# A change to a kernel

A Trainium2 kernel in raw Bass. Each change is traced through the code before it is run; then its result is given, and at the end why.

## The inputs

From the reference program:

~~~python
kernel_name = 'mk_adaln_d1_jaxref_r4_a59ed6'
~~~

The reference program's inputs, by name, type and shape:

~~~text
L0_attn_x: float32 [1, 2048, 1024]
L0_attn_A_log: float32 [1024, 16]
L0_attn_D: float32 [1024]
L0_attn_x_proj_w: float32 [64, 1024]
L0_attn_dt_proj_w: float32 [1024, 32]
L0_attn_dt_proj_b: float32 [1024]
L0_ffn_gate_w: float32 [2752, 1024]
L0_ffn_up_w: float32 [2752, 1024]
L0_ffn_down_w: float32 [1024, 2752]
L0_ffn_gate_a: float32 [16, 1024]
L0_ffn_gate_b: float32 [2752, 16]
L0_ffn_up_a: float32 [16, 1024]
L0_ffn_up_b: float32 [2752, 16]
L0_ffn_down_a: float32 [16, 2752]
L0_ffn_down_b: float32 [1024, 16]
L0_c: float32 [1, 1024]
L0_wmod: float32 [1024, 6144]
~~~

## The kernel

This version passes the check below. Parts that the changes do not touch are left out, as marked.

~~~python
from contextlib import ExitStack
import concourse.bass as bass
from concourse import mybir
ALU = mybir.AluOpType
ACT = mybir.ActivationFunctionType
F32 = mybir.dt.float32
F32R = mybir.dt.float32r
P = 128
D = 1024
ND = D // P
TOKENS = 2048
T = 512
CHUNKS = TOKENS // T
NS = 16
RANK = 32
HID = 2752
NH = -(-HID // P)
LORA = 16
LORA_AT = HID % P
EPS = 1e-5
PAIRS = ND // 2
GROUPS = NS * PAIRS
LOG1P = [0.9999999403953552, -0.4999949336051941, 0.3331909477710724, -0.24842961132526398,
         0.19105929136276245, -0.13663087785243988, 0.07822412997484207, -0.029504142701625824,
         0.005232425406575203]
MOD_ORDER = [1, 0, 2, 3, 4, 5]
CA, SA, GA, SB, CB, GB = range(6)
MOD_SLOTS = 16
PARTS = [(0, 8), (8, 15), (15, NH)]
PART_MAX = 8
UNITS = [("lora_a", 0, 0)]
for part, (k0, k1) in enumerate(PARTS):
# ... lines 33 to 35 left out
NU = len(UNITS)
GU_COLS = (ND + 1) * P
LA_COLS = 2 * 2 * LORA
TD_COLS = LORA_AT + LORA
SLOT = GU_COLS
RAW_SLOTS, HI_SLOTS = 2, 3
AHEAD_SPLIT, AHEAD_LOAD = 2, 4
assert NU % RAW_SLOTS == 0 and NU % HI_SLOTS == 0 and NU % 2 == 0
def unit_at(*unit):
    return UNITS.index(unit)
def unit_cols(u):
    kind, part, _ = UNITS[u % NU]
    n = PARTS[part][1] - PARTS[part][0]
    return {"lora_a": ND * LA_COLS, "gate": GU_COLS, "up": GU_COLS, "lora_down": n * TD_COLS, "down": n * P}[kind]
PIECES = [(("sums", 0), 1), (("center", 0), 6), (("scale", 0), 9), (("project", 0), 7)]
PIECES += [(("dt", i), 13) for i in range(PAIRS)]
PIECES += [(("group", g), 3.6) for g in range(GROUPS)]
PIECES += [(("sums", 1), 1), (("center", 1), 6), (("scale", 1), 9)]
SCAN_UNITS = 68
def scan_at():
    total = sum(w for _, w in PIECES)
    at, done = [[] for _ in range(NU)], 0.0
    for piece, w in PIECES:
        at[min(NU - 1, int(done / total * SCAN_UNITS))].append(piece)
        done += w
    return at
SCAN_AT = scan_at()
def build(nc, x_c, mod_w, cT, ident, x_proj, dt_proj, dt_bias, a_log, d_vec, w_la, w_gu, w_td, w_dn, out_c):
    acc_dram = nc.dram_tensor("acc_scratch", (CHUNKS, P, ND, T), F32, kind="Internal").ap()
    with ExitStack() as ctx:
        def sb(name, shape, dt=F32, to=ctx):
            return to.enter_context(nc.sbuf_tensor(name, shape, dt))
        def sem(name):
            return ctx.enter_context(nc.semaphore(name))
        y = sb("y", [P, ND, T])
        hb = sb("hb", [P, ND, T])
        dtb = sb("dtb", [P, ND, T])
        ring = sb("ring", [P, 3, 2, T])
# ... lines 74 to 97 left out
        xhi = sb("xhi", [P, ND, T], F32R)
        xlo = sb("xlo", [P, ND, T], F32R)
        hhi = sb("hhi", [P, PART_MAX, T], F32R)
        hlo = sb("hlo", [P, PART_MAX, T], F32R)
        FP = ctx.enter_context(nc.psum_tensor("FP", [P, 2, T], F32))
        DA = ctx.enter_context(nc.psum_tensor("DA", [P, 2, T], F32))
        BB = ctx.enter_context(nc.psum_tensor("BB", [P, 2, T], F32))
        CC = ctx.enter_context(nc.psum_tensor("CC", [P, 2, T], F32))
# ... lines 106 to 110 left out
        pe_sums, pe_xp, pe_dt, pe_bc = sem("sums_ready"), sem("xproj_ready"), sem("dt_raw_ready"), sem("bc_ready")
        pe_unit, pe_mod = sem("unit_done"), sem("mod_ready")
        a_step, a_sq, a_seed, a_h = sem("scalar_step"), sem("squares_ready"), sem("rsqrt_seed_ready"), sem("h_ready")
        a_h2, a_xs, a_sp = sem("h2_hi_ready"), sem("xs_rounded"), sem("softplus_parts_ready")
# ... lines 115 to 117 left out
        v_const, v_step, v_mod = sem("vector_const_ready"), sem("vector_step"), sem("mod_vectors_ready")
        v_center, v_norm, v_xs, v_yinit = sem("centered"), sem("normed"), sem("xs_split"), sem("y_started")
# ... lines 120 to 122 left out
        g_lo, g_add, g_hlo, g_h2 = sem("weight_lo_ready"), sem("y_added"), sem("hidden_lo_ready"), sem("h2_lo_ready")
        N_CONST = 7 * 16
        N_HID = NH + 1
        tmp = [ring[:, 0, 0, :], ring[:, 0, 1, :], ring[:, 1, 0, :], ring[:, 1, 1, :]]
        def pair(t, q):
            return t[:, 2 * q:2 * q + 2, :]
        def over_pair(bank):
            return bank.unsqueeze(1).to_broadcast([P, 2, T])
        def used_by(c, n):
            return c * NU + n + 1
        def done_by(c, n):
            return c * NU + n + 1
        def split_by(c, n):
            return c * NH + n + 1
        def stored_by(c, n):
            return (c * 12 + n + 1) * 16
        def modc(which, i):
            return mod[:, which, i:i + 1]
        def down_seq(part, m):
            return m % 2, part * (ND // 2) + m // 2
        block = ctx.enter_context(nc.Block())
        @block.sync
        def _(sp):
            def load_raw(c, u):
                kind, part, j = UNITS[u % NU]
                k0, k1 = PARTS[part]
                src = {"lora_a": lambda: w_la, "gate": lambda: w_gu[j, 0], "up": lambda: w_gu[j, 1],
                       "lora_down": lambda: w_td[:, k0:k1, :], "down": lambda: w_dn[j, :, k0:k1, :]}[kind]()
                dst = raw[:, u % RAW_SLOTS, 0:unit_cols(u)]
                if len(src.shape) == 3:
                    dst = dst.rearrange("p (k m) -> p k m", k=k1 - k0)
                if c is not None:
                    sp.wait_ge(a_hi, c * NU + u - 1)
                    sp.wait_ge(g_lo, c * NU + u - 1)
                sp.dma_start(dst, src).then_inc(d_raw[u % RAW_SLOTS], 16)
            def store_x2(c):
                sp.wait_ge(g_add, (c + 1) * GROUPS)
                sp.dma_start(acc_dram[c], y[:, :, :]).then_inc(d_x2, 16)
            def load_x(c):
                sp.wait_ge(d_x2, c * 16)
                sp.wait_ge(v_center, 16 * c)
                sp.dma_start(y[:, :, :], x_c[c]).then_inc(d_x, 16)
            def load_part(c, part, m):
# ... lines 166 to 177 left out
            def store_part(c, part, m):
                s, _ = down_seq(part, m)
                to = out_c if part == 2 else acc_dram
                sp.wait_ge(v_used, used_by(c, unit_at("down", part, m) + 1))
                sp.dma_start(to[c, :, m, :], pout[:, s, :]).then_inc(d_pout[s], 16)
# ... lines 183 to 223 left out
        def _(pe):
            def sums(c, k, of, bank):
                for i in range(ND):
                    last = nc.tensor.matmul(bank, ones[:, :], of[:, i, :], start=(i == 0), stop=(i == ND - 1))
                last.then_inc(pe_sums, 1)
            def scan_piece(c, kind, n):
                if kind == "sums":
                    if n == 0:
                        pe.wait_ge(d_x, (c + 1) * 16)
                    else:
                        pe.wait_ge(g_add, (c + 1) * GROUPS)
                        pe.wait_ge(v_hc, (c + 1) * GROUPS)
                    sums(c, n, y, BB[:, 0, :])
                elif kind == "scale":
                    pe.wait_ge(a_sq, 8 * c + 4 * n + 4)
                    sums(c, n, dtb, BB[:, 1, :])
                elif kind == "project":
                    pe.wait_ge(a_h, c + 1)
                    for i in range(ND):
                        last = nc.tensor.matmul(CC[:, 0, :], xpw[:, i, :], hb[:, i, :], start=(i == 0), stop=(i == ND - 1))
                    last.then_inc(pe_xp, 1)
                elif kind == "dt":
                    pe.wait_ge(a_xs, c + 1)
                    pe.wait_ge(a_sp, c * PAIRS + n)
                    for a in range(2):
                        i = 2 * n + a
                        last = nc.tensor.matmul(DA[:, a, :], dtw[:, i * P:(i + 1) * P], xdt[:, :], start=True, stop=True)
                    last.then_inc(pe_dt, 1)
                elif kind == "group" and n % PAIRS == 0:
                    s = n // PAIRS
                    if s == 0:
                        pe.wait_ge(v_xs, c + 1)
                    elif s >= 2:
                        pe.wait_ge(v_hc, c * GROUPS + PAIRS * (s - 1))
                    for bank, row in ((BB, RANK + s), (CC, RANK + NS + s)):
                        last = nc.tensor.matmul(bank[:, s % 2, :], sel[:, row:row + 1].to_broadcast([P, P]), xs[:, :],
                                                start=True, stop=True)
                    last.then_inc(pe_bc, 1)
            def products(out, pairs):
                n = len(pairs)
                for k, ((w_hi, w_lo), (x_hi, x_lo)) in enumerate(pairs):
                    for e, (w, x) in enumerate(((w_hi, x_hi), (w_hi, x_lo), (w_lo, x_hi))):
                        last = nc.tensor.matmul(out, w, x, start=(k == 0 and e == 0), stop=(k == n - 1 and e == 2))
                return last
            def unit(c, u):
                kind, part, j = UNITS[u]
                s, bank = u % HI_SLOTS, FP[:, u % 2, :]
                hi, lo = whi[:, s, :], wlo[:, s, :]
                k0, k1 = PARTS[part]
                pe.wait_ge(g_lo, c * NU + u + 1)
                pe.wait_ge(v_used, used_by(c, max(0, u - 1)))
                if kind == "lora_a":
                    pe.wait_ge(a_h2, c + 1)
                    pe.wait_ge(g_h2, c + 1)
                    last = products(FP[0:LA_COLS, u % 2, :], [
                        ((hi[:, k * LA_COLS:(k + 1) * LA_COLS], lo[:, k * LA_COLS:(k + 1) * LA_COLS]),
                         (xhi[:, k, :], xlo[:, k, :])) for k in range(ND)])
                elif kind in ("gate", "up"):
                    for k in range(ND):
                        at = slice(k * P, (k + 1) * P)
# ... lines 284 to 286 left out
                    if j == 0:
                        pe.wait_ge(v_used, used_by(c, 1))
                    nc.tensor.matmul(bank, lo[0:LA_COLS // 2, ND * P:], ts[0:LA_COLS // 2, :], start=False, stop=False)
                    last = nc.tensor.matmul(bank, hi[0:LA_COLS, ND * P:], ts[:, :], start=False, stop=True)
                else:
                    w = TD_COLS if kind == "lora_down" else P
                    n = k1 - k0
                    if kind == "lora_down":
                        pe.wait_ge(g_hlo, split_by(c, k1))
                    elif j == 0 and part == 2:
                        n -= 1
# ... lines 298 to 302 left out
                    else:
                        for k, ((w_hi, w_lo), (x_hi, x_lo)) in enumerate(pairs):
                            if k == n:
                                pe.wait_ge(v_hlo, c + 1)
                            for e, (a, b) in enumerate(((w_hi, x_hi), (w_hi, x_lo), (w_lo, x_hi))):
                                last = nc.tensor.matmul(out, a, b, start=(k == 0 and e == 0), stop=(k == n and e == 2))
                last.then_inc(pe_unit, 1)
            def mods(a, b):
                for n in range(a, b):
                    pe.wait_ge(d_modw[n % MOD_SLOTS], (n // MOD_SLOTS + 1) * 16)
                    col = FP[:, n // (3 * ND), n % (3 * ND):n % (3 * ND) + 1]
                    for k in range(ND):
                        last = nc.tensor.matmul(col, modw[:, n % MOD_SLOTS, k, :], vec[:, 3, k:k + 1],
                                                start=(k == 0), stop=(k == ND - 1))
                    last.then_inc(pe_mod, 1)
            pe.sem_inc(pe_unit, 1)
            pe.wait_ge(v_const, 2)
            pe.wait_ge(d_const, N_CONST)
            pe.wait_ge(a_const, 3)
            for kind, n in [p for p, _ in PIECES]:
                if (kind, n) == ("project", 0):
                    mods(0, 3 * ND)
                if (kind, n) == ("group", 2 * PAIRS):
                    mods(3 * ND, 6 * ND)
                scan_piece(0, kind, n)
            pe.wait_ge(v_mod, 2)
            with pe.Fori(0, CHUNKS - 1) as c:
                for u in range(NU):
# ... lines 331 to 334 left out
                unit(CHUNKS - 1, u)
        @block.scalar
        def _(act):
            PER = 2 * 2 + PAIRS + 1
            def scan_piece(c, kind, n):
                if kind == "center":
                    for q in range(PAIRS):
                        act.wait_ge(v_center, (2 * c + n) * 8 + 2 * q + 2)
                        nc.scalar.activation(pair(dtb, q), pair(hb, q), ACT.Square).then_inc(a_sq, 1)
                elif kind == "scale":
                    at = c * PER + (2 + PAIRS) * n
                    act.wait_ge(pe_sums, 4 * c + 2 * n + 2)
                    nc.scalar.activation(tmp[0], BB[:, 1, :], ACT.Ln, scale=1.0 / D, bias=epsc[:, :]).then_inc(a_step, 1)
                    act.wait_ge(a_step, at + 1)
                    nc.scalar.activation(tmp[1], tmp[0], ACT.Exp, scale=-0.5).then_inc(a_step, 1)
                    act.wait_ge(a_step, at + 2)
                    nc.scalar.activation(tmp[2], tmp[1], ACT.Square).then_inc(a_seed, 1)
                    if n == 0:
                        if isinstance(c, int) and c == 0:
                            act.wait_ge(v_mod, 1)
                        for i in range(ND):
                            if i % 2 == 0:
                                act.wait_ge(v_norm, 8 * c + i // 2 + 1)
                            last = nc.scalar.activation(hb[:, i, :], hb[:, i, :], ACT.Identity, scale=modc(CA, i), bias=modc(SA, i))
                        last.then_inc(a_h, 1)
                    else:
                        if isinstance(c, int) and c == 0:
                            act.wait_ge(v_mod, 2)
                        else:
                            act.wait_ge(pe_unit, done_by(c - 1, LAST_UP + 1))
                        for i in range(ND):
                            if i % 2 == 0:
                                act.wait_ge(v_norm, 8 * c + 4 + i // 2 + 1)
                            last = nc.scalar.activation(xhi[:, i, :], hb[:, i, :], ACT.Identity, scale=modc(CB, i), bias=modc(SB, i))
                        last.then_inc(a_step, 1)
                        act.wait_ge(a_step, at + 3)
                        for i in range(ND):
                            last = nc.scalar.activation(hb[:, i, :], hb[:, i, :], ACT.Identity, scale=modc(CB, i), bias=modc(SB, i))
                        last.then_inc(a_h2, 1)
                elif kind == "project":
                    act.wait_ge(pe_xp, c + 1)
                    if not (isinstance(c, int) and c == 0):
                        act.wait_ge(pe_bc, c * NS)
                        act.wait_ge(pe_dt, c * PAIRS)
                    nc.scalar.activation(xs[:, :], CC[:, 0, :], ACT.Copy)
                    nc.scalar.activation(xdt[:, :], CC[0:RANK, 0, :], ACT.Copy).then_inc(a_xs, 1)
                elif kind == "dt":
                    act.wait_ge(pe_dt, c * PAIRS + n + 1)
                    if n >= 2:
                        act.wait_ge(v_dt, c * PAIRS + n - 1)
                    for a in range(2):
                        i = 2 * n + a
                        nc.scalar.activation(ring[:, n % 2, a, :], DA[:, a, :], ACT.Abs, bias=vec[:, 0, i:i + 1])
                        e = nc.scalar.activation(dtb[:, i, :], DA[:, a, :], ACT.Relu, bias=vec[:, 0, i:i + 1])
                    e.then_inc(a_step, 1)
                    act.wait_ge(a_step, c * PER + 2 + n + 1)
                    nc.scalar.activation(ring[:, n % 2, :, :], ring[:, n % 2, :, :], ACT.Exp, scale=-1.0).then_inc(a_sp, 1)
                elif kind == "group":
                    s, q = divmod(n, PAIRS)
                    if s == 0:
                        act.wait_ge(v_dt, c * PAIRS + q + 1)
                    for a in range(2):
                        i = 2 * q + a
                        act.wait_ge(v_scan[a], c * GROUPS + n)
                        nc.scalar.activation(DA[:, a, :], dtb[:, i, :], ACT.Exp,
                                             scale=aneg[:, i * NS + s:i * NS + s + 1]).then_inc(a_da[a], 1)
            def split_hi(c, u, first=False):
                s, r, w = u % HI_SLOTS, u % RAW_SLOTS, unit_cols(u)
                act.wait_ge(d_raw[r], 16 * (c * (NU // RAW_SLOTS) + u // RAW_SLOTS + 1))
                if not first:
                    act.wait_ge(pe_unit, done_by(c, max(0, u - HI_SLOTS + 1)))
                nc.scalar.activation(whi[:, s, 0:w], raw[:, r, 0:w], ACT.Copy).then_inc(a_hi, 1)
            def before(c, u):
                kind, part, j = UNITS[u - 1]
                bank = (u - 1) % 2
                if kind == "lora_a":
                    act.wait_ge(pe_unit, done_by(c, u))
                    nc.scalar.activation(ts[:, :], FP[0:LA_COLS, bank, :], ACT.Copy).then_inc(a_ls, 1)
                elif kind == "gate":
                    act.wait_ge(pe_unit, done_by(c, u))
                    act.wait_ge(g_hlo, split_by(c, max(0, j - 1)))
                    nc.scalar.activation(hid[:, j % 2, :], FP[:, bank, :], ACT.Tanh, scale=0.5).then_inc(a_th, 1)
            def after(c, u):
                kind, part, j = UNITS[u - 1]
                if kind == "up":
                    act.wait_ge(v_used, used_by(c, u))
                    nc.scalar.activation(hhi[:, j - PARTS[part][0], :], hid[:, j % 2, :], ACT.Copy).then_inc(a_hh, 1)
                elif kind == "lora_down" and part == 2:
                    act.wait_ge(v_used, used_by(c, u))
                    at = slice(LORA_AT, LORA_AT + LORA)
                    nc.scalar.activation(hhi[at, NH - 1 - PARTS[2][0], :], hid[at, NH % 2, :], ACT.Copy).then_inc(a_hh, 1)
            act.wait_ge(d_const, N_CONST)
            act.wait_ge(v_const, 1)
            nc.scalar.activation(small[:, 0, :], vec[:, 2, :], ACT.Tanh, scale=0.5).then_inc(a_const, 1)
            nc.scalar.activation(aneg[:, :], aneg[:, :], ACT.Exp).then_inc(a_const, 1)
            nc.scalar.activation(sel[:, :], identf[:, :], ACT.Copy).then_inc(a_const, 1)
            for kind, n in [p for p, _ in PIECES]:
                scan_piece(0, kind, n)
                if (kind, n) == ("group", 3 * PAIRS):
                    for u in range(AHEAD_SPLIT):
                        split_hi(0, u, first=True)
            with act.Fori(0, CHUNKS - 1) as c:
                for u in range(NU):
# ... lines 438 to 452 left out
        def _(dve):
            PER = 2 * 3 + PAIRS * (len(LOG1P) + 1)
            V = nc.vector
            def dbx(c, g):
                s, q = divmod(g, PAIRS)
                if q == 0:
                    dve.wait_ge(pe_bc, c * NS + s + 1)
                if g >= 3:
                    dve.wait_ge(g_add, c * GROUPS + g - 2)
                V.tensor_tensor(ring[:, g % 3, :, :], pair(hb, q), over_pair(BB[:, s % 2, :]), ALU.mult).then_inc(v_dbx, 1)
            def scan_piece(c, kind, n):
                if kind == "center":
                    dve.wait_ge(pe_sums, 4 * c + 2 * n + 1)
                    if n == 0 and not (isinstance(c, int) and c == 0):
                        dve.wait_ge(g_h2, c)
                    for q in range(PAIRS):
                        V.scalar_tensor_tensor(out=pair(hb, q), in0=over_pair(BB[:, 0, :]), scalar=-1.0 / D,
                                               in1=pair(y, q), op0=ALU.mult, op1=ALU.add).then_inc(v_center, 2)
                elif kind == "scale":
                    at = c * PER + (3 + PAIRS * (len(LOG1P) + 1)) * n
                    dve.wait_ge(a_seed, 2 * c + n + 1)
                    V.tensor_scalar(tmp[3], BB[:, 1, :], 1.0 / D, EPS, ALU.mult, ALU.add).then_inc(v_step, 1)
                    dve.wait_ge(v_step, at + 1)
                    V.scalar_tensor_tensor(out=tmp[3], in0=tmp[3], scalar=-0.5, in1=tmp[2], op0=ALU.mult, op1=ALU.mult).then_inc(v_step, 1)
                    dve.wait_ge(v_step, at + 2)
                    V.scalar_tensor_tensor(out=tmp[0], in0=tmp[3], scalar=1.5, in1=tmp[1], op0=ALU.add, op1=ALU.mult).then_inc(v_step, 1)
                    dve.wait_ge(v_step, at + 3)
                    for q in range(PAIRS):
                        V.tensor_tensor(pair(hb, q), pair(hb, q), over_pair(tmp[0]), ALU.mult).then_inc(v_norm, 1)
                elif kind == "project":
                    dve.wait_ge(a_h, c + 1)
                    for i in range(ND):
                        last = V.scalar_tensor_tensor(out=y[:, i, :], in0=hb[:, i, :], scalar=gad[:, i:i + 1], in1=y[:, i, :],
                                                      op0=ALU.mult, op1=ALU.add)
                    last.then_inc(v_yinit, 1)
                    dve.wait_ge(a_xs, c + 1)
                    V.tensor_tensor(xs[64:128, :], CC[64:128, 0, :], xs[64:128, :].bitcast(F32), ALU.subtract).then_inc(v_xs, 1)
                elif kind == "dt":
                    at = c * PER + 3 + n * (len(LOG1P) + 1)
                    dve.wait_ge(a_sp, c * PAIRS + n + 1)
                    e, poly = ring[:, n % 2, :, :], ring[:, 2, :, :]
                    V.tensor_scalar(poly, e, LOG1P[-1], None, ALU.mult).then_inc(v_step, 1)
                    for k, coefficient in enumerate(LOG1P[-2::-1]):
                        dve.wait_ge(v_step, at + k + 1)
                        V.scalar_tensor_tensor(out=poly, in0=poly, scalar=coefficient, in1=e, op0=ALU.add, op1=ALU.mult).then_inc(v_step, 1)
                    dve.wait_ge(v_step, at + len(LOG1P))
                    V.tensor_tensor(pair(dtb, n), pair(dtb, n), poly, ALU.add).then_inc(v_step, 1)
                    dve.wait_ge(v_step, at + len(LOG1P) + 1)
                    if n == 0:
                        dve.wait_ge(v_yinit, c + 1)
                    for i in (2 * n, 2 * n + 1):
                        last = V.scalar_tensor_tensor(out=hb[:, i, :], in0=dtb[:, i, :], scalar=modc(GA, i), in1=hb[:, i, :],
                                                      op0=ALU.mult, op1=ALU.mult)
                    last.then_inc(v_dt, 1)
                elif kind == "group":
                    s, q = divmod(n, PAIRS)
                    if n == 0:
                        dve.wait_ge(v_dt, (c + 1) * PAIRS)
                        dbx(c, 0)
                    buf = ring[:, n % 3, :, :]
                    dve.wait_ge(v_dbx, c * GROUPS + n + 1)
                    for a in range(2):
                        i = 2 * q + a
                        dve.wait_ge(a_da[a], c * GROUPS + n + 1)
                        initial = 0.0 if isinstance(c, int) and c == 0 else hst[:, s * ND + i:s * ND + i + 1]
                        V.tensor_tensor_scan(buf[:, a, :], DA[:, a, :], buf[:, a, :], initial, ALU.mult, ALU.add).then_inc(v_scan[a], 1)
                    if n + 1 < GROUPS:
                        dbx(c, n + 1)
                    for a in range(2):
                        dve.wait_ge(v_scan[a], c * GROUPS + n + 1)
                    V.tensor_copy(hst[:, s * ND + 2 * q:s * ND + 2 * q + 2], buf[:, :, T - 1]).then_inc(v_save, 1)
                    dve.wait_ge(v_save, c * GROUPS + n + 1)
                    V.tensor_tensor(buf, buf, over_pair(CC[:, s % 2, :]), ALU.mult).then_inc(v_hc, 1)
            def used(c, u):
                kind, part, j = UNITS[u - 1]
                bank = (u - 1) % 2
                h = hid[:, j % 2, :]
                if kind == "lora_a":
                    dve.wait_ge(a_ls, c + 1)
                    V.tensor_tensor(ts[32:64, :], FP[32:64, bank, :], ts[32:64, :].bitcast(F32), ALU.subtract).then_inc(v_used, 1)
                elif kind == "gate":
                    dve.wait_ge(a_th, c * NH + j + 1)
                    V.scalar_tensor_tensor(out=h, in0=h, scalar=1.0, in1=FP[:, bank, :], op0=ALU.add, op1=ALU.mult).then_inc(v_used, 1)
                elif kind == "up":
                    dve.wait_ge(pe_unit, done_by(c, u))
                    dve.wait_ge(v_used, used_by(c, u - 1))
                    V.scalar_tensor_tensor(out=h, in0=h, scalar=0.5, in1=FP[:, bank, :], op0=ALU.mult, op1=ALU.mult).then_inc(v_used, 1)
                elif kind == "lora_down":
                    at = slice(LORA_AT, LORA_AT + LORA)
                    dve.wait_ge(pe_unit, done_by(c, u))
                    if part == 0:
                        V.tensor_copy(tda[at, :], FP[at, bank, :]).then_inc(v_used, 1)
                    elif part == 1:
                        V.tensor_tensor(tda[at, :], FP[at, bank, :], tda[at, :], ALU.add).then_inc(v_used, 1)
                    else:
                        dve.wait_ge(g_hlo, split_by(c, NH - 1))
                        V.tensor_tensor(hid[at, NH % 2, :], FP[at, bank, :], tda[at, :], ALU.add).then_inc(v_used, 1)
                else:
                    if (part, j) == (2, 0):
                        dve.wait_ge(a_hh, (c + 1) * N_HID)
                        at, k = slice(LORA_AT, LORA_AT + LORA), NH - 1 - PARTS[2][0]
                        V.tensor_tensor(hlo[at, k, :], hid[at, NH % 2, :], hhi[at, k, :].bitcast(F32), ALU.subtract).then_inc(v_hlo, 1)
                    s, k = down_seq(part, j)
                    dve.wait_ge(pe_unit, done_by(c, u))
                    dve.wait_ge(d_pin[s], (c * 12 + k + 1) * 16)
                    dve.wait_ge(d_pout[s], stored_by(c, k))
                    V.scalar_tensor_tensor(out=pout[:, s, :], in0=FP[:, bank, :], scalar=modc(GB, j), in1=pin[:, s, :],
                                           op0=ALU.mult, op1=ALU.add).then_inc(v_used, 1)
            def mod_vectors():
                n = [0]
                def then(ins):
                    n[0] += 1
                    ins.then_inc(v_const, 1)
                    dve.wait_ge(v_const, 2 + n[0])
                def away_from_zero(v):
                    then(V.tensor_scalar(small[:, 0, :], v, 0.0, 2.0, ALU.is_ge, ALU.mult))
                    then(V.scalar_tensor_tensor(out=small[:, 1, :], in0=v, scalar=-1.0, in1=v, op0=ALU.mult, op1=ALU.max))
                    then(V.tensor_scalar(small[:, 1, :], small[:, 1, :], 0.25, None, ALU.max))
                    then(V.scalar_tensor_tensor(out=v, in0=small[:, 0, :], scalar=-1.0, in1=small[:, 1, :], op0=ALU.add, op1=ALU.mult))
                def first():
                    dve.wait_ge(pe_mod, 3 * ND)
                    then(V.tensor_copy(mod[:, 0:3, :], FP[:, 0, 0:3 * ND].rearrange("p (a b) -> p a b", a=3)))
                    then(V.tensor_scalar(mod[:, CA, :], mod[:, CA, :], 1.0, None, ALU.add))
                    away_from_zero(mod[:, GA, :])
                    dve.wait_ge(a_const, 2)
                    then(V.tensor_scalar(aneg[:, :], aneg[:, :], -1.0, None, ALU.mult))
                    V.tensor_tensor(gad[:, :], mod[:, GA, :], vec[:, 1, :], ALU.mult).then_inc(v_mod, 1)
                    dve.wait_ge(v_mod, 1)
                def second():
                    dve.wait_ge(pe_mod, 6 * ND)
                    then(V.tensor_copy(mod[:, 3:6, :], FP[:, 1, 0:3 * ND].rearrange("p (a b) -> p a b", a=3)))
                    then(V.tensor_scalar(mod[:, CB, :], mod[:, CB, :], 1.0, None, ALU.add))
                    away_from_zero(mod[:, GB, :])
                    V.tensor_copy(small[:, 0, :], mod[:, GB, :]).then_inc(v_mod, 1)
                return first, second
            dve.sem_inc(v_used, 1)
# ... lines 589 to 591 left out
            dve.wait_ge(a_const, 1)
            V.scalar_tensor_tensor(out=small[:, 0, :], in0=small[:, 0, :], scalar=1.0, in1=vec[:, 2, :],
                                   op0=ALU.add, op1=ALU.mult).then_inc(v_c, 1)
            dve.wait_ge(v_c, 1)
            V.tensor_scalar(vec[:, 3, :], small[:, 0, :], 0.5, None, ALU.mult).then_inc(v_const, 1)
            mod_first, mod_second = mod_vectors()
            for kind, n in [p for p, _ in PIECES]:
                if (kind, n) == ("project", 0):
                    mod_first()
                scan_piece(0, kind, n)
                if (kind, n) == ("group", 3 * PAIRS):
                    mod_second()
            with dve.Fori(0, CHUNKS - 1) as c:
                for u in range(NU):
# ... lines 606 to 613 left out
        def _(pool):
            G = nc.gpsimd
            def scan_piece(c, kind, n):
                if kind == "group":
                    q = n % PAIRS
                    pool.wait_ge(v_hc, c * GROUPS + n + 1)
                    if n >= PAIRS:
                        pool.wait_ge(g_add, c * GROUPS + n - PAIRS + 1)
                    G.tensor_tensor(pair(y, q), pair(y, q), ring[:, n % 3, :, :], ALU.add).then_inc(g_add, 1)
                elif kind == "scale" and n == 1:
                    pool.wait_ge(a_h2, c + 1)
                    for q in range(PAIRS):
                        last = G.tensor_tensor(pair(xlo, q), pair(hb, q), pair(xhi, q).bitcast(F32), ALU.subtract)
                    last.then_inc(g_h2, 1)
            def split_lo(c, u):
                s, r, w = u % HI_SLOTS, u % RAW_SLOTS, unit_cols(u)
                pool.wait_ge(a_hi, c * NU + u + 1)
                G.tensor_tensor(wlo[:, s, 0:w], raw[:, r, 0:w], whi[:, s, 0:w].bitcast(F32), ALU.subtract).then_inc(g_lo, 1)
            def after(c, u):
                kind, part, j = UNITS[u - 1]
                if kind == "up":
                    pool.wait_ge(a_hh, c * N_HID + j + 1)
                    k = j - PARTS[part][0]
                    G.tensor_tensor(hlo[:, k, :], hid[:, j % 2, :], hhi[:, k, :].bitcast(F32), ALU.subtract).then_inc(g_hlo, 1)
            pool.sem_inc(g_hlo, 1)
            for kind, n in [p for p, _ in PIECES]:
                scan_piece(0, kind, n)
                if (kind, n) == ("group", 3 * PAIRS):
                    for u in range(AHEAD_SPLIT):
                        split_lo(0, u)
            with pool.Fori(0, CHUNKS - 1) as c:
                for u in range(NU):
# ... lines 646 to 655 left out
LAST_UP = max(u for u, unit in enumerate(UNITS) if unit[0] == "up")
# ... lines 657 to 660 left out
    def columns(v):
        return v.reshape(ND, P).T
    def blocks(w, rows):
        padded = np.zeros((rows, w.shape[1]), w.dtype)
        padded[:w.shape[0]] = w
        return padded.reshape(rows, w.shape[1] // P, P).transpose(2, 1, 0)
# ... lines 667 to 692 left out
def kernel(**inputs):
    import numpy as np
    import concourse.bacc as bacc
    from concourse.bass_utils import run_bass_kernel_spmd
    nc = bacc.Bacc("TRN2", target_bir_lowering=False, num_devices=1)
    arrays = {n: np.ascontiguousarray(a) for n, a in layout(**{k: np.asarray(v) for k, v in inputs.items()}).items()}
    args = {n: nc.dram_tensor(n, a.shape, F32, kind="ExternalInput").ap() for n, a in arrays.items()}
    out_c = nc.dram_tensor("out_c", (CHUNKS, P, ND, T), F32, kind="ExternalOutput").ap()
    build(nc, **args, out_c=out_c)
    r = run_bass_kernel_spmd(nc, [arrays], core_ids=[0])
    return np.ascontiguousarray(r.results[0]["out_c"].transpose(0, 3, 2, 1)).reshape(1, TOKENS, D)
~~~

## The check

Each version is built for the chip and then run in the instruction-level simulator with its race detector on. The run must end, and the outputs must be finite and agree with the reference within bounds. A version can fail by a data race, a semaphore race, a deadlock, NaN or inf, wrong values, a read of memory that it has not written, or a refusal by the build. The simulator fills memory that was never written with NaN and refuses most reads of bytes that still belong to an earlier tile.

## Change 1, to the kernel above

~~~diff
--- before.py
+++ after.py
@@ -47,18 +47,39 @@
     kind, part, _ = UNITS[u % NU]
     n = PARTS[part][1] - PARTS[part][0]
     return {"lora_a": ND * LA_COLS, "gate": GU_COLS, "up": GU_COLS, "lora_down": n * TD_COLS, "down": n * P}[kind]
-PIECES = [(("sums", 0), 1), (("center", 0), 6), (("scale", 0), 9), (("project", 0), 7)]
-PIECES += [(("dt", i), 13) for i in range(PAIRS)]
-PIECES += [(("group", g), 3.6) for g in range(GROUPS)]
-PIECES += [(("sums", 1), 1), (("center", 1), 6), (("scale", 1), 9)]
-SCAN_UNITS = 68
+POLY = 3
+PIECES = [((None, 0), 20)]
+def norm_pieces(n):
+    at = [(n * PAIRS + q) for q in range(PAIRS)]
+    return ([(("sums", n), 0.1), ((None, 0), 7)] + [(("center", k), 1.3) for k in at] + [((None, 0), 2), (("squares", n), 0.1)]
+            + [((None, 0), 8), (("rstd", n), 4)] + [(("norm", k), 1.3) for k in at])
+PIECES += norm_pieces(0)
+PIECES += [(("start", 0), 2.5), (("project", 0), 0.1), (("start", 1), 2.5), (("split", 0), 2), (("dt", 0), 1)]
+for q in range(PAIRS):
+    PIECES += [(("poly", q * POLY + k), 3.7) for k in range(POLY)]
+    if q + 1 < PAIRS:
+        PIECES += [(("dt", q + 1), 0.1)]
+    PIECES += [(("u", q), 2.6)]
+for g in range(GROUPS):
+    PIECES += [(("states", g), 1.3), (("group", g), 2.5)]
+PIECES += norm_pieces(1) + [(("h2", q), 0.5) for q in range(PAIRS)]
+SCAN_SHARE = 0.985
+def unit_passes(u):
+    kind, part, _ = UNITS[u]
+    n = PARTS[part][1] - PARTS[part][0]
+    return {"lora_a": 3 * ND, "gate": 3 * ND + 2, "up": 3 * ND + 2}.get(kind, 3 * n)
 def scan_at():
-    total = sum(w for _, w in PIECES)
-    at, done = [[] for _ in range(NU)], 0.0
+    total, passes = sum(w for _, w in PIECES), sum(unit_passes(u) for u in range(NU))
+    at, done, u, ended = [[] for _ in range(NU)], 0.0, 0, unit_passes(0)
     for piece, w in PIECES:
-        at[min(NU - 1, int(done / total * SCAN_UNITS))].append(piece)
+        while u + 1 < NU and done / total * SCAN_SHARE * passes >= ended:
+            u += 1
+            ended += unit_passes(u)
+        if piece[0] is not None:
+            at[u].append(piece)
         done += w
     return at
+PIECES_ALONE = [piece for piece, _ in PIECES if piece[0] is not None]
 SCAN_AT = scan_at()
 def build(nc, x_c, mod_w, cT, ident, x_proj, dt_proj, dt_bias, a_log, d_vec, w_la, w_gu, w_td, w_dn, out_c):
     acc_dram = nc.dram_tensor("acc_scratch", (CHUNKS, P, ND, T), F32, kind="Internal").ap()
@@ -234,11 +255,11 @@
                         pe.wait_ge(g_add, (c + 1) * GROUPS)
                         pe.wait_ge(v_hc, (c + 1) * GROUPS)
                     sums(c, n, y, BB[:, 0, :])
-                elif kind == "scale":
+                elif kind == "squares":
                     pe.wait_ge(a_sq, 8 * c + 4 * n + 4)
                     sums(c, n, dtb, BB[:, 1, :])
                 elif kind == "project":
-                    pe.wait_ge(a_h, c + 1)
+                    pe.wait_ge(a_h, PAIRS * (c + 1))
                     for i in range(ND):
                         last = nc.tensor.matmul(CC[:, 0, :], xpw[:, i, :], hb[:, i, :], start=(i == 0), stop=(i == ND - 1))
                     last.then_inc(pe_xp, 1)
@@ -249,7 +270,7 @@
                         i = 2 * n + a
                         last = nc.tensor.matmul(DA[:, a, :], dtw[:, i * P:(i + 1) * P], xdt[:, :], start=True, stop=True)
                     last.then_inc(pe_dt, 1)
-                elif kind == "group" and n % PAIRS == 0:
+                elif kind == "states" and n % PAIRS == 0:
                     s = n // PAIRS
                     if s == 0:
                         pe.wait_ge(v_xs, c + 1)
@@ -273,8 +294,8 @@
                 pe.wait_ge(g_lo, c * NU + u + 1)
                 pe.wait_ge(v_used, used_by(c, max(0, u - 1)))
                 if kind == "lora_a":
-                    pe.wait_ge(a_h2, c + 1)
-                    pe.wait_ge(g_h2, c + 1)
+                    pe.wait_ge(a_h2, PAIRS * (c + 1))
+                    pe.wait_ge(g_h2, PAIRS * (c + 1))
                     last = products(FP[0:LA_COLS, u % 2, :], [
                         ((hi[:, k * LA_COLS:(k + 1) * LA_COLS], lo[:, k * LA_COLS:(k + 1) * LA_COLS]),
                          (xhi[:, k, :], xlo[:, k, :])) for k in range(ND)])
@@ -319,7 +340,7 @@
             pe.wait_ge(v_const, 2)
             pe.wait_ge(d_const, N_CONST)
             pe.wait_ge(a_const, 3)
-            for kind, n in [p for p, _ in PIECES]:
+            for kind, n in PIECES_ALONE:
                 if (kind, n) == ("project", 0):
                     mods(0, 3 * ND)
                 if (kind, n) == ("group", 2 * PAIRS):
@@ -338,10 +359,10 @@
             PER = 2 * 2 + PAIRS + 1
             def scan_piece(c, kind, n):
                 if kind == "center":
-                    for q in range(PAIRS):
-                        act.wait_ge(v_center, (2 * c + n) * 8 + 2 * q + 2)
-                        nc.scalar.activation(pair(dtb, q), pair(hb, q), ACT.Square).then_inc(a_sq, 1)
-                elif kind == "scale":
+                    q = n % PAIRS
+                    act.wait_ge(v_center, 16 * c + 2 * n + 2)
+                    nc.scalar.activation(pair(dtb, q), pair(hb, q), ACT.Square).then_inc(a_sq, 1)
+                elif kind == "rstd":
                     at = c * PER + (2 + PAIRS) * n
                     act.wait_ge(pe_sums, 4 * c + 2 * n + 2)
                     nc.scalar.activation(tmp[0], BB[:, 1, :], ACT.Ln, scale=1.0 / D, bias=epsc[:, :]).then_inc(a_step, 1)
@@ -349,28 +370,28 @@
                     nc.scalar.activation(tmp[1], tmp[0], ACT.Exp, scale=-0.5).then_inc(a_step, 1)
                     act.wait_ge(a_step, at + 2)
                     nc.scalar.activation(tmp[2], tmp[1], ACT.Square).then_inc(a_seed, 1)
+                    if isinstance(c, int) and c == 0:
+                        act.wait_ge(v_mod, n + 1)
+                    elif n == 1:
+                        act.wait_ge(pe_unit, done_by(c - 1, LAST_UP + 1))
+                elif kind == "norm":
+                    n, q = divmod(n, PAIRS)
+                    act.wait_ge(v_norm, 8 * c + PAIRS * n + q + 1)
+                    for i in (2 * q, 2 * q + 1):
+                        if n == 0:
+                            last = nc.scalar.activation(hb[:, i, :], hb[:, i, :], ACT.Identity, scale=modc(CA, i), bias=modc(SA, i))
+                        else:
+                            last = nc.scalar.activation(xhi[:, i, :], hb[:, i, :], ACT.Identity, scale=modc(CB, i), bias=modc(SB, i))
                     if n == 0:
-                        if isinstance(c, int) and c == 0:
-                            act.wait_ge(v_mod, 1)
-                        for i in range(ND):
-                            if i % 2 == 0:
-                                act.wait_ge(v_norm, 8 * c + i // 2 + 1)
-                            last = nc.scalar.activation(hb[:, i, :], hb[:, i, :], ACT.Identity, scale=modc(CA, i), bias=modc(SA, i))
                         last.then_inc(a_h, 1)
-                    else:
-                        if isinstance(c, int) and c == 0:
-                            act.wait_ge(v_mod, 2)
-                        else:
-                            act.wait_ge(pe_unit, done_by(c - 1, LAST_UP + 1))
-                        for i in range(ND):
-                            if i % 2 == 0:
-                                act.wait_ge(v_norm, 8 * c + 4 + i // 2 + 1)
-                            last = nc.scalar.activation(xhi[:, i, :], hb[:, i, :], ACT.Identity, scale=modc(CB, i), bias=modc(SB, i))
+                    elif q == PAIRS - 1:
                         last.then_inc(a_step, 1)
-                        act.wait_ge(a_step, at + 3)
-                        for i in range(ND):
-                            last = nc.scalar.activation(hb[:, i, :], hb[:, i, :], ACT.Identity, scale=modc(CB, i), bias=modc(SB, i))
-                        last.then_inc(a_h2, 1)
+                elif kind == "h2":
+                    if n == 0:
+                        act.wait_ge(a_step, (c + 1) * PER)
+                    for i in (2 * n, 2 * n + 1):
+                        last = nc.scalar.activation(hb[:, i, :], hb[:, i, :], ACT.Identity, scale=modc(CB, i), bias=modc(SB, i))
+                    last.then_inc(a_h2, 1)
                 elif kind == "project":
                     act.wait_ge(pe_xp, c + 1)
                     if not (isinstance(c, int) and c == 0):
@@ -389,7 +410,7 @@
                     e.then_inc(a_step, 1)
                     act.wait_ge(a_step, c * PER + 2 + n + 1)
                     nc.scalar.activation(ring[:, n % 2, :, :], ring[:, n % 2, :, :], ACT.Exp, scale=-1.0).then_inc(a_sp, 1)
-                elif kind == "group":
+                elif kind == "states":
                     s, q = divmod(n, PAIRS)
                     if s == 0:
                         act.wait_ge(v_dt, c * PAIRS + q + 1)
@@ -428,7 +449,7 @@
             nc.scalar.activation(small[:, 0, :], vec[:, 2, :], ACT.Tanh, scale=0.5).then_inc(a_const, 1)
             nc.scalar.activation(aneg[:, :], aneg[:, :], ACT.Exp).then_inc(a_const, 1)
             nc.scalar.activation(sel[:, :], identf[:, :], ACT.Copy).then_inc(a_const, 1)
-            for kind, n in [p for p, _ in PIECES]:
+            for kind, n in PIECES_ALONE:
                 scan_piece(0, kind, n)
                 if (kind, n) == ("group", 3 * PAIRS):
                     for u in range(AHEAD_SPLIT):
@@ -462,13 +483,14 @@
                 V.tensor_tensor(ring[:, g % 3, :, :], pair(hb, q), over_pair(BB[:, s % 2, :]), ALU.mult).then_inc(v_dbx, 1)
             def scan_piece(c, kind, n):
                 if kind == "center":
-                    dve.wait_ge(pe_sums, 4 * c + 2 * n + 1)
-                    if n == 0 and not (isinstance(c, int) and c == 0):
-                        dve.wait_ge(g_h2, c)
-                    for q in range(PAIRS):
-                        V.scalar_tensor_tensor(out=pair(hb, q), in0=over_pair(BB[:, 0, :]), scalar=-1.0 / D,
-                                               in1=pair(y, q), op0=ALU.mult, op1=ALU.add).then_inc(v_center, 2)
-                elif kind == "scale":
+                    ln, q = divmod(n, PAIRS)
+                    if q == 0:
+                        dve.wait_ge(pe_sums, 4 * c + 2 * ln + 1)
+                        if ln == 0 and not (isinstance(c, int) and c == 0):
+                            dve.wait_ge(g_h2, PAIRS * c)
+                    V.scalar_tensor_tensor(out=pair(hb, q), in0=over_pair(BB[:, 0, :]), scalar=-1.0 / D,
+                                           in1=pair(y, q), op0=ALU.mult, op1=ALU.add).then_inc(v_center, 2)
+                elif kind == "rstd":
                     at = c * PER + (3 + PAIRS * (len(LOG1P) + 1)) * n
                     dve.wait_ge(a_seed, 2 * c + n + 1)
                     V.tensor_scalar(tmp[3], BB[:, 1, :], 1.0 / D, EPS, ALU.mult, ALU.add).then_inc(v_step, 1)
@@ -477,34 +499,44 @@
                     dve.wait_ge(v_step, at + 2)
                     V.scalar_tensor_tensor(out=tmp[0], in0=tmp[3], scalar=1.5, in1=tmp[1], op0=ALU.add, op1=ALU.mult).then_inc(v_step, 1)
                     dve.wait_ge(v_step, at + 3)
-                    for q in range(PAIRS):
-                        V.tensor_tensor(pair(hb, q), pair(hb, q), over_pair(tmp[0]), ALU.mult).then_inc(v_norm, 1)
-                elif kind == "project":
-                    dve.wait_ge(a_h, c + 1)
-                    for i in range(ND):
+                elif kind == "norm":
+                    q = n % PAIRS
+                    V.tensor_tensor(pair(hb, q), pair(hb, q), over_pair(tmp[0]), ALU.mult).then_inc(v_norm, 1)
+                elif kind == "start":
+                    for i in range(n * PAIRS, (n + 1) * PAIRS):
+                        if i % 2 == 0:
+                            dve.wait_ge(a_h, PAIRS * c + i // 2 + 1)
                         last = V.scalar_tensor_tensor(out=y[:, i, :], in0=hb[:, i, :], scalar=gad[:, i:i + 1], in1=y[:, i, :],
                                                       op0=ALU.mult, op1=ALU.add)
                     last.then_inc(v_yinit, 1)
+                elif kind == "split":
                     dve.wait_ge(a_xs, c + 1)
                     V.tensor_tensor(xs[64:128, :], CC[64:128, 0, :], xs[64:128, :].bitcast(F32), ALU.subtract).then_inc(v_xs, 1)
-                elif kind == "dt":
+                elif kind == "poly":
+                    n, k0 = divmod(n, POLY)
                     at = c * PER + 3 + n * (len(LOG1P) + 1)
-                    dve.wait_ge(a_sp, c * PAIRS + n + 1)
                     e, poly = ring[:, n % 2, :, :], ring[:, 2, :, :]
-                    V.tensor_scalar(poly, e, LOG1P[-1], None, ALU.mult).then_inc(v_step, 1)
-                    for k, coefficient in enumerate(LOG1P[-2::-1]):
-                        dve.wait_ge(v_step, at + k + 1)
-                        V.scalar_tensor_tensor(out=poly, in0=poly, scalar=coefficient, in1=e, op0=ALU.add, op1=ALU.mult).then_inc(v_step, 1)
-                    dve.wait_ge(v_step, at + len(LOG1P))
-                    V.tensor_tensor(pair(dtb, n), pair(dtb, n), poly, ALU.add).then_inc(v_step, 1)
-                    dve.wait_ge(v_step, at + len(LOG1P) + 1)
+                    steps = len(LOG1P) // POLY
+                    if k0 == 0:
+                        dve.wait_ge(a_sp, c * PAIRS + n + 1)
+                    for k in range(k0 * steps, (k0 + 1) * steps):
+                        if k == 0:
+                            V.tensor_scalar(poly, e, LOG1P[-1], None, ALU.mult).then_inc(v_step, 1)
+                        else:
+                            dve.wait_ge(v_step, at + k)
+                            V.scalar_tensor_tensor(out=poly, in0=poly, scalar=LOG1P[-1 - k], in1=e, op0=ALU.add, op1=ALU.mult).then_inc(v_step, 1)
+                elif kind == "u":
+                    at = c * PER + 3 + n * (len(LOG1P) + 1) + len(LOG1P)
+                    dve.wait_ge(v_step, at)
+                    V.tensor_tensor(pair(dtb, n), pair(dtb, n), ring[:, 2, :, :], ALU.add).then_inc(v_step, 1)
+                    dve.wait_ge(v_step, at + 1)
                     if n == 0:
-                        dve.wait_ge(v_yinit, c + 1)
+                        dve.wait_ge(v_yinit, 2 * (c + 1))
                     for i in (2 * n, 2 * n + 1):
                         last = V.scalar_tensor_tensor(out=hb[:, i, :], in0=dtb[:, i, :], scalar=modc(GA, i), in1=hb[:, i, :],
                                                       op0=ALU.mult, op1=ALU.mult)
                     last.then_inc(v_dt, 1)
-                elif kind == "group":
+                elif kind == "states":
                     s, q = divmod(n, PAIRS)
                     if n == 0:
                         dve.wait_ge(v_dt, (c + 1) * PAIRS)
@@ -516,6 +548,9 @@
                         dve.wait_ge(a_da[a], c * GROUPS + n + 1)
                         initial = 0.0 if isinstance(c, int) and c == 0 else hst[:, s * ND + i:s * ND + i + 1]
                         V.tensor_tensor_scan(buf[:, a, :], DA[:, a, :], buf[:, a, :], initial, ALU.mult, ALU.add).then_inc(v_scan[a], 1)
+                elif kind == "group":
+                    s, q = divmod(n, PAIRS)
+                    buf = ring[:, n % 3, :, :]
                     if n + 1 < GROUPS:
                         dbx(c, n + 1)
                     for a in range(2):
@@ -595,8 +630,8 @@
             dve.wait_ge(v_c, 1)
             V.tensor_scalar(vec[:, 3, :], small[:, 0, :], 0.5, None, ALU.mult).then_inc(v_const, 1)
             mod_first, mod_second = mod_vectors()
-            for kind, n in [p for p, _ in PIECES]:
-                if (kind, n) == ("project", 0):
+            for kind, n in PIECES_ALONE:
+                if (kind, n) == ("start", 0):
                     mod_first()
                 scan_piece(0, kind, n)
                 if (kind, n) == ("group", 3 * PAIRS):
@@ -620,11 +655,9 @@
                     if n >= PAIRS:
                         pool.wait_ge(g_add, c * GROUPS + n - PAIRS + 1)
                     G.tensor_tensor(pair(y, q), pair(y, q), ring[:, n % 3, :, :], ALU.add).then_inc(g_add, 1)
-                elif kind == "scale" and n == 1:
-                    pool.wait_ge(a_h2, c + 1)
-                    for q in range(PAIRS):
-                        last = G.tensor_tensor(pair(xlo, q), pair(hb, q), pair(xhi, q).bitcast(F32), ALU.subtract)
-                    last.then_inc(g_h2, 1)
+                elif kind == "h2":
+                    pool.wait_ge(a_h2, PAIRS * c + n + 1)
+                    G.tensor_tensor(pair(xlo, n), pair(hb, n), pair(xhi, n).bitcast(F32), ALU.subtract).then_inc(g_h2, 1)
             def split_lo(c, u):
                 s, r, w = u % HI_SLOTS, u % RAW_SLOTS, unit_cols(u)
                 pool.wait_ge(a_hi, c * NU + u + 1)
@@ -636,7 +669,7 @@
                     k = j - PARTS[part][0]
                     G.tensor_tensor(hlo[:, k, :], hid[:, j % 2, :], hhi[:, k, :].bitcast(F32), ALU.subtract).then_inc(g_hlo, 1)
             pool.sem_inc(g_hlo, 1)
-            for kind, n in [p for p, _ in PIECES]:
+            for kind, n in PIECES_ALONE:
                 scan_piece(0, kind, n)
                 if (kind, n) == ("group", 3 * PAIRS):
                     for u in range(AHEAD_SPLIT):
~~~

### Trace

1. The hunks, in order.
 - Piece table: `PIECES` is rebuilt with idle entries `(None, 0)`, new kinds `squares`, `rstd`, `norm`, `start`, `split`, `poly`, `u`, `states`, `h2`; `scan_at` places by matmul passes; `PIECES_ALONE` drops the idle entries.
 - PE: `scale` becomes `squares` (BB[:,1]); `project` waits `a_h` at 4(c+1); broadcasts move to `states`; `lora_a` waits `a_h2`, `g_h2` at 4(c+1); prologue list.
 - Scalar: `center` is one pair per piece; `rstd` (tmp, `a_step`, `a_seed`, plus the `v_mod`/`pe_unit` waits); `norm` (hb, xhi); `h2` (hb); `states` (DA).
 - Vector: `center`, `rstd`, `norm` cut up; `start` (y, `v_yinit` twice), `split` (xs), `poly`/`u` (ring, dtb, hb), `states`/`group`; `mod_first` before `("start", 0)`.
 - Pool: `h2` per pair (xlo, `g_h2`).

2. Semaphore totals per chunk.
 - `v_center`: 8 pieces times 2 = 16. Scalar waits `16 * c + 2 * n + 2`: n=0 gives 2, n=4 gives 10, n=7 gives 16. `load_x` still waits 16c.
 - `a_sq`: 8; PE waits 8c+4, then 8c+8.
 - `v_norm`: 8; the wait `8 * c + PAIRS * n + q + 1` gives 1..4, then 5..8.
 - `a_h`: 4; `start` 0 waits 4c+1, 4c+2, and `start` 1 waits 4c+3, 4c+4.
 - `v_yinit`: 2; `u` 0 waits 2(c+1). `a_h2` and `g_h2`: 4 each; the later `center` waits `PAIRS * c`.
 Each has one producing engine, whose queue is strict FIFO by the Trainium skill's PSUM page. The counts agree.

3. Scalar `a_step`, PER = 9. `rstd` 0 adds 2, four `dt` pieces add 4 (waits 9c+3..9c+6), `rstd` 1 starts at 9c+6 and adds 2, and the last `norm` adds 1, total 9. `h2` waits `(c + 1) * PER`, so every xhi write that reads hb is complete before hb is overwritten.

4. Vector `v_step`, PER = 46. `rstd` 0 adds 3; each n adds 9 from `poly` and 1 from `u`; `rstd` 1 starts at 43 and adds 3. For n=0, at=3: k=0 is the `tensor_scalar` with LOG1P[-1]; k=1 waits 4 and uses LOG1P[-2]; k=4 waits 7; k=8 waits 11 and uses LOG1P[-9], the first entry. `u` waits 12, adds, then waits 13. Does a poly step read poly stale across pieces? Every k>0 and `u` carry their own wait, so no. The coefficients match the removed `LOG1P[-2::-1]` walk.

5. Ring reuse. tmp[0] is ring[:,0,0], read by the Vector `norm` pieces. Can Scalar `dt` 0 overwrite it first? `dt` 0 waits `pe_dt`, which follows `a_xs`, `pe_xp`, `a_h` at 4(c+1), and each `a_h` follows `v_norm`. Closed. `dt` 2 waits `v_dt` at 4c+1, given by `u` 0, which precedes it in the list. `dt` 1 writes slot 1 while poly 0 uses slots 0 and 2. Slot 2's last Pool reader, group 62, is covered by `g_add` before `sums` 1.

6. hb and dtb. Vector `norm` overwrites hb after Scalar squared it: `a_seed` comes after all four squares on Scalar. PE reads dtb for `squares` after `a_sq`, and Scalar rewrites dtb only after `pe_sums`. `u` overwrites hb, which PE read for `project`: `a_sp` follows `pe_dt`, `a_xs`, `pe_xp`. `start` reads hb on Vector before `u`. Pool reads hb pair n after `a_h2` at 4c+n+1, while Scalar writes only later pairs.

7. PSUM. Centers read BB[:,0] while PE next writes BB[:,1], a different bank, and only after all four `a_sq`. `states` 0 and 1 write BB and CC after `v_xs`, which follows `center`, `rstd` and `split` on Vector. Later ones wait `v_hc` at `c * GROUPS + PAIRS * (s - 1)`: s=2 needs 4, s=8 needs 28, s=15 needs 56, all reads of the same bank's previous state. `sums` 0 of the next chunk waits `d_x`, and that load waits all 16 `v_center`. Scalar's DA writes in `states` wait `v_scan[a]`. No bank is left unguarded.

8. Prologue cycle? Scalar `rstd` 0 waits `v_mod` 1. Vector runs `norm` 0..3 without Scalar's norm, then `mod_first`, which needs `pe_mod` 24. PE reaches `mods(0, 3 * ND)` straight after `squares` 0, before the `a_h` wait inside `project`. Then `v_mod` releases Scalar, `a_h` rises, and `start` proceeds. gad is written before `start` reads it. For the second half PE issues `mods` before `("group", 8)`, Vector reads after `("group", 12)`, and Scalar waits `v_mod` 2 later. No cycle.

9. Placement. Weights: 20 + 2(31.6) + 8.1 + 55.1 + 243.2 + 2 = 391.6. Passes: 24 + 44·26 + 66 + 528 = 1762. Scale: 0.985·1762/391.6 = 4.432 passes per weight. The first real piece is at 88.6, unit 3 (ends 24, 50, 76, 102). The line that appends UNITS is left out; taking gates/ups, lora_down, downs per part, the last `up` is unit 62, ending at 1573. `rstd` 1 begins at 380.4, or 1685.9 passes, unit 68. Is `pe_unit` at LAST_UP+1 demanded before Scalar has fed that unit? 68 is past 62, so no. The `h2` pieces at 1726.7..1733.4 fall in unit 70 (ends 1741), before the next lora_a.

10. A forward dependence: Vector `group` 4s-1 calls `dbx(c, n + 1)`, which waits `pe_bc` from PE `states` 4s, later in the list. The two begin at 497.7 + 67.37s and 508.8 + 67.37s passes, 11 apart, so at most one unit boundary (each unit is 21 or more) separates them. The dangerous boundary would be last `up` to lora_down, since lora_down waits `g_hlo`. The ends 1020 and 1573 fall in no window (s would be 7.6..7.75 and above 15). The old placement straddled as well: group 31 at 39.48 and group 32 at 40.24 units. The order of piece and unit inside the PE loop is left out; the separation has not grown beyond that old one.

11. The other new splits look only backward: `poly` needs `a_sp` of its earlier `dt`; `states` n needs `v_scan` of n-1 and a `dbx` issued in `group` n-1; `dbx` g needs Pool's group g-3. Scalar `states` n needs Vector `states` n-1 and, for s = 0, `v_dt` from an earlier `u`. Pool y adds follow `v_hc`, hence both `start` pieces. Each `states` precedes its `group` on every engine.

12. Operands: no instruction has a new memory kind; Pool's touch only SBUF, and partition ranges are unchanged. The fused scan, save and multiply keep their `v_scan` and `v_save` waits. xlo and xhi are overwritten only after the `pe_unit` wait now in `rstd`, earlier on Scalar's own queue.

13. Weighing: no fault was met. The riskiest new thing is Scalar's early wait for the last `up` inside `rstd`, closed by `act.wait_ge(pe_unit, done_by(c - 1, LAST_UP + 1))` landing in unit 68. The residual risk is a deadlock through the left-out loop bodies. The forecast is a pass.

Verdict before the run: it passes the check (chance of passing: 89 in 100).

### Result

The version deadlocked.

~~~text
DeadlockException: Deadlock detected!
simulate(): machine quiescent with 41 timeline(s) still parked — deadlock:
  core 0 I-11112: parked on SemWait { wait: SyncWait { sync_type: semaphore, id: 154, ant_name: Some("state_c_ready"), wait_mode: sem_ge_reg, wait_value: None, wait_reg: Some("Pool_tmp_11109") }, receive_overhead_ns: 8 }
  core 0 I-2904: parked on SemWait { wait: SyncWait { sync_type: semaphore, id: 163, ant_name: Some("hidden_lo_ready"), wait_mode: sem_ge_reg, wait_value: None, wait_reg: Some("PE_tmp_2901") }, receive_overhead_ns: 29 }
~~~

## Trying a fix

Pool is parked on `state_c_ready` (likely `v_hc`), PE on `hidden_lo_ready`, the name of `g_hlo`. With the unit order the trace took, `lora_down` of part 1 is unit 40, passes 1020 to 1041. The new `scan_at` puts `group` 31 at 1036.6, unit 40, and `states` 32 at 1047.7, unit 41. Vector's `group` 31 calls `dbx(c, n + 1)`, which waits `pe_bc` from `states` 32 before `v_hc` rises. Pool waits for that `v_hc` likely before its `after`, which raises `g_hlo`; PE waits for `g_hlo` in unit 40, ahead of `states` 32. A repair can remove Vector's forward dependence: the first `dbx` of each state then goes in its own `states` piece. Tuning `SCAN_SHARE` would only move the boundary. Only `q == 0` calls wait on `pe_bc`, so the other look-ahead calls stay.

~~~diff
--- before.py
+++ after.py
@@ -541,5 +541,6 @@
                     if n == 0:
                         dve.wait_ge(v_dt, (c + 1) * PAIRS)
-                        dbx(c, 0)
+                    if q == 0:
+                        dbx(c, n)
                     buf = ring[:, n % 3, :, :]
                     dve.wait_ge(v_dbx, c * GROUPS + n + 1)
@@ -552,5 +553,5 @@
                     s, q = divmod(n, PAIRS)
                     buf = ring[:, n % 3, :, :]
-                    if n + 1 < GROUPS:
+                    if (n + 1) % PAIRS:
                         dbx(c, n + 1)
                     for a in range(2):
~~~

Every group still gets exactly one `dbx`, in the same order, so the `v_dbx` counts hold; its `g_add` wait still guards the ring slot. PE's `states` piece now stands in the same place as the `dbx` that needs it, so no Vector piece looks ahead of PE's list. The remaining risk is a second circular wait or a race in the left-out loop bodies or the sync queue's placement. A pass is likely. Chance of passing: 85 in 100.

The patched version passed the check.

The run confirms that taking Vector's wait for the next state's broadcast out of `group` 4s-1 ends the deadlock; the patched version was not run on a chip. The order of units and the order inside a slot rest on left-out lines. The patch cures the fault. It gives up the look-ahead `dbx` at the 15 later state starts, now issued after the previous group's output multiply. The piece table, keeping the two pieces in one slot, is another place to mend.

## Why change 1 failed

The deciding rule comes from the code: a broadcast must not lie behind a PE wait that depends on Vector's later work. Before the change, `group` 32 issued state 8's broadcast at 40.24, in the slot of `lora_down` itself, and the passing run implies that PE reached it before that unit's wait. A chip would hang too: the Trainium skill's page on hangs names unsatisfiable semaphore waits as a cause.

The trace in hindsight. Step 10 found the forward dependence and the right positions, then went wrong at "The dangerous boundary would be last `up` to lora_down". It tested only 1020 and 1573. The printed `kind, part, j = UNITS[u - 1]` in Vector's `used` and in Pool's `after`, which raises `g_hlo`, shows a lag of one slot. So the boundary at the end of `lora_down`, 1041, is the one that decides here; the old placement straddled the boundary before `lora_down` and passed.

Step 10 also leaned on "the separation has not grown". Distance was not the test; which PE wait lies between the two pieces was.

Step 11's point that the other splits it lists look only backward stands; step 13's "no fault was met" and the forecast of a pass fall with step 10. Step 13 also chose the wrong wait as the riskiest, though the residual risk it named, a deadlock through the left-out loop bodies, is what happened. The patched version removes the forward dependence, so it needs no test of boundaries for these pieces.

To carry over. When a change moves pieces among the slots of interleaved engine loops, place every wait on a later piece by slot number and test each boundary it crosses against the waits of the unit in between, counting any handler that works on `UNITS[u - 1]` one slot late.
